# A change to a kernel

A Trainium2 kernel in raw Bass. Each change is traced through the code before it is run; then its result is given, and at the end why.

## The inputs

The reference program's inputs, by name, type and shape:

~~~text
L0_attn_a_x: float32 [8, 512, 128]
L0_attn_a_w_qkv: float32 [384, 128]
L0_attn_a_b_qkv: float32 [384]
L0_attn_a_w_out: float32 [128, 128]
L0_attn_a_b_out: float32 [128]
L0_attn_b_Wq: float32 [128, 128]
L0_attn_b_Wk: float32 [128, 128]
L0_attn_b_Wv: float32 [128, 128]
L0_attn_b_Wo: float32 [128, 128]
L0_ffn_w_gate: int32 [384, 128]
L0_ffn_w_up: int32 [384, 128]
L0_ffn_w_down: int32 [128, 384]
~~~

## The kernel

This version passes the check below. Parts that the changes do not touch are left out, as marked.

~~~python
import math
from contextlib import ExitStack
import concourse.bass as bass
from concourse import mybir
ALU = mybir.AluOpType
ACT = mybir.ActivationFunctionType
F32 = mybir.dt.float32
BF16 = mybir.dt.bfloat16
I32 = mybir.dt.int32
AX_X = mybir.AxisListType.X
P = 128
EPS = 1e-5
NEG = -1e30
QSCALE = 8.0 ** -0.5
CLIP = 1e-8
LOG_CLIP = math.log(CLIP)
DMA = 16
def hybrid_block(nc, x, w_qkv, b_qkv, w_out, b_out, wq_b, wk_b, wv_b, wo_b, w_gate, w_up, w_down, out):
    B, T, D = x.shape
    H, HD = 16, D // 16
    NT = T // P
    FC = w_gate.shape[0] // P
    RATIO = min(8, max(1, T // 64))
    L = T // RATIO
    GPT = P // RATIO
    HH = min(128, int(T * 0.1))
    NK = L + HH
    HPO = H // 2
    assert D == P and T == 512 and NK <= P
    Q_PART = (0, 0, 1, 1, 0, 2)
    K_PART = (0, 1, 0, 1, 2, 0)
    NPAIR = len(Q_PART)
    AL = 4
    A_SC = AL + NPAIR * HD
    A_MX = A_SC + 3
    B_SC = NPAIR * HD
    B_MX = B_SC + 3
    TILES = (((0, 0),), ((1, 0), (3, T - P)), ((2, 0),))
    WIDTH = (T, T, T - 2 * P)
    with ExitStack() as ctx:
        def sb(name, shape, dt=F32):
            return ctx.enter_context(nc.sbuf_tensor(name, shape, dt))
        def sem(name):
            return ctx.enter_context(nc.semaphore(name))
        bank = [ctx.enter_context(nc.psum_tensor(f"bank{i}", [P, 512], F32)) for i in range(8)]
# ... lines 46 to 83 left out
        k_stacks = sb("k_stacks", [P, H, T], BF16)
        qst = [q_stacks[64 * s:64 * s + 64, :, :] for s in range(2)]
        kst = [k_stacks[64 * s:64 * s + 64, :, :] for s in range(2)]
        nm = [sb(f"nm{s}", [P, NT, H]) for s in range(2)]
        qsm = sb("qsm", [64, H, T], BF16)
# ... lines 89 to 91 left out
        vA = sb("vA", [P, NT, H, HD + 1])
        pT = [sb(f"pT{i}", [P, sum(WIDTH)]) for i in range(2)]
        rzo = [sb(f"rzo{s}", [P, HPO, NT]) for s in range(2)]
        o = [sb(f"o{s}", [P, NT, P]) for s in range(2)]
# ... lines 96 to 118 left out
        NE = 8
        E = setup[:, :].rearrange("p (n t) -> p n t", n=NE)
        alibi = sb("alibi", [1, AL + 1, T], BF16)
        junk = sb("junk", [P, T])
        spare = sb("spare", [P, 1])
        nmB = sb("nmB", [P, H, NT])
        Z = sb("Z", [P, H, NT])
        lnZ = sb("lnZ", [P, H, NT])
        thr = sb("thr", [P, H, NT])
        acc = sb("acc", [P, H, NT])
# ... lines 129 to 139 left out
        sel = sb("sel", [P, NT, HH])
        kcat = sb("kcat", [P, NK])
        krest = sb("krest", [P, NK])
        kcp = sb("kcp", [P, 3, NK], BF16)
        kcst = sb("kcst", [64, H, NK], BF16)
        vcat = sb("vcat", [P, H, HD])
        vsm = sb("vsm", [P, H, HD + 1])
        p2 = [sb(f"p2_{i}", [P, T]) for i in range(2)]
        part_dram = [nc.dram_tensor(f"part_dram{s}", [B, P, 2, 3, T], BF16, kind="Internal").ap() for s in range(2)]
        x2_dram = nc.dram_tensor("x2_dram", [B, T, D], F32, kind="Internal").ap()
        nm_dram = [nc.dram_tensor(f"nm_dram{s}", [H, 3, T], BF16, kind="Internal").ap() for s in range(2)]
        kcp_dram = nc.dram_tensor("kcp_dram", [P, 3, NK], BF16, kind="Internal").ap()
# ... lines 152 to 188 left out
        s_mrow = [sem(f"maxima_rows_loaded{s}") for s in range(2)]
        s_s2 = [sem(f"scores_minus_max{s}") for s in range(2)]
        s_p = [sem(f"probabilities{s}") for s in range(2)]
        s_pv = [sem(f"heads_weighted{s}") for s in range(2)]
        s_rzo = [sem(f"sums_inverted{s}") for s in range(2)]
        s_o = [sem(f"heads_normalised{s}") for s in range(2)]
# ... lines 195 to 217 left out
        s_rden = sem("compressed_denominators_inverted")
        s_cat = sem("compressed_in_place")
        s_bs = sem("full_scores")
        s_bm = sem("full_maxima")
        s_be = sem("full_exponentials")
        s_bz = sem("full_log_sums")
        s_bt = sem("clip_thresholds")
        s_bn = sem("entropy_sums")
        s_brz = sem("full_sums_inverted")
        s_bi = sem("influences")
        s_imp = sem("importance_steps")
        s_dg = sem("importance_diagonals")
# ... lines 230 to 237 left out
        PT_AT = {0: 0, 1: T, 3: T + T - P, 2: 2 * T}
        def stack_rows(st_, j, base):
            return st_[base + j * HD:base + (j + 1) * HD, :, :]
        with nc.Block() as block:
            @block.sync
            def _(sp):
# ... lines 244 to 262 left out
                for r in range(AL):
                    sp.dma_start(qst[0][r:r + 1, :, :], q_rows[r].broadcast_to([1, H, T])).then_inc(s_rows, DMA)
                    sp.dma_start(kst[0][r:r + 1, :, :], k_rows[r].broadcast_to([1, H, T])).then_inc(s_rows, DMA)
                for r in range(3):
                    sp.dma_start(kst[0][A_SC + r:A_SC + r + 1, :, :], ones_row).then_inc(s_rows, DMA)
                    sp.dma_start(kcst[B_SC + r:B_SC + r + 1, :, :],
                                 alibi[:, AL:AL + 1, 0:NK].broadcast_to([1, H, NK])).then_inc(s_rows, DMA)
                sp.wait_ge(s_rows, (2 * AL + 6) * DMA)
            @block.gpsimd
# ... lines 272 to 307 left out
            def _(act):
                act.preload_act_table_set("natural_log_exp_and_others")
                for n, dst in enumerate((wqkvT[:, 0:P], wqkvT[:, P:2 * P], wqkvT[:, 2 * P:3 * P], woutT[:, :])):
                    act.wait_ge(s_wtr, n + 1)
                    act.activation(dst, bank[n][:, 0:P], ACT.Copy).then_inc(s_wev, 1)
                for i, w in enumerate((wgT, wuT, wdT)):
                    for c in range(FC):
                        n = 4 + i * FC + c
                        act.wait_ge(s_wtr, n + 1)
                        act.activation(w[:, c, :], bank[n % 8][:, 0:P], ACT.Copy).then_inc(s_wev, 1)
            @block.vector
            def _(dve):
                dve.wait_ge(s_const, 3)
                dve.tensor_copy(iota_f[:, :], iota_i[:, :]).then_inc(s_cdve, 1)
                dve.tensor_copy(alibi[:, 0:AL, :], alibi_i[:, :, :]).then_inc(s_cdve, 1)
                dve.wait_ge(s_w, 14 * DMA)
                dve.tensor_scalar(bqs[:, :], bqk[:, 0:1], QSCALE, None, ALU.mult).then_inc(s_cdve, 1)
                dve.tensor_scalar(wfp[:, :, :], wint[:, :, :], 1.0 / 127.0, None, ALU.mult).then_inc(s_wfp, 1)
            @block.tensor
            def _(pe):
                pe.wait_ge(s_const, 3)
                pe.wait_ge(s_w, 14 * DMA)
                for n in range(4):
                    pe.transpose(bank[n][:, 0:P], wload[:, n, :], identf[:, :]).then_inc(s_wtr, 1)
                pe.wait_ge(s_wfp, 1)
                for i in range(3):
                    for c in range(FC):
                        n = 4 + i * FC + c
                        if n >= 8:
                            pe.wait_ge(s_wev, n - 7)
                        pe.transpose(bank[n % 8][:, 0:P], wfp[:, i, c * P:(c + 1) * P], identf[:, :]).then_inc(s_wtr, 1)
                pe.wait_ge(s_wev, 4 + 3 * FC)
        RING = (bank[0], bank[1], bank[2], bank[6])
        RN = len(RING)
        INFL_AT = HPO * NT * (HD + 1)
        NMAIN = NT * H
        infl_ps = bank[5][:, INFL_AT:INFL_AT + NMAIN]
        A2_AT = 8
        S2_AT = 42
        def a2_tiles(n):
            return [u for u in range(3 * H) if A2_AT + (2 * u) // 3 == n]
        def s1_heads(n):
            return range(2 * n, 2 * n + 2) if n < H // 2 else ()
        def s2_heads(n):
            return range(2 * (n - S2_AT), 2 * (n - S2_AT) + 2) if S2_AT <= n < S2_AT + H // 2 else ()
        CAUSAL = (((3, 0),), ((0, 0), (2, P)), ((1, 0),))
        def one_pass(i, a, p, m, s):
            with nc.Block() as block:
                @block.sync
                def _(sp):
                    if p:
                        sp.dma_start(xs[0][:, :, :],
                                     x[bass.ds(i + 1, 1), :, :].rearrange("a (t p) d -> p (a t) d", p=P)
                                     ).then_inc(s_xin, DMA)
                    if s:
                        for j, pt in enumerate(Q_PART):
                            sp.dma_start(qsm[j * HD:(j + 1) * HD, :, :],
                                         part_dram[1][bass.ds(i - 2, 1), :, 0, pt, :].rearrange(
                                             "a (h d) t -> (a d) h t", d=HD)).then_inc(s_qsm, DMA)
                        sp.dma_start(x2s[:, :, :],
                                     x2_dram[bass.ds(i - 2, 1), :, :].rearrange("a (t p) d -> p (a t) d", p=P)
                                     ).then_inc(s_x2ld, DMA)
                        sp.wait_ge(s_ka, 2)
                        sp.wait_ge(s_kp, 2)
                        sp.dma_start(kcp_dram, kcp[:, :, :]).then_inc(s_kd, DMA)
                        sp.wait_ge(s_kd, DMA)
                        for j, pt in enumerate(K_PART):
                            sp.dma_start(stack_rows(kcst, j, 0),
                                         kcp_dram[:, pt, :].rearrange("(h d) t -> d h t", d=HD)).then_inc(s_kc, DMA)
                    if m:
                        sp.wait_ge(s_hi[1], 4)
                        sp.wait_ge(s_rest[1], 4)
# ... lines 380 to 382 left out
                        sp.wait_ge(s_pd[1], DMA)
                        for k, (stk, parts) in enumerate(((qst[1], Q_PART), (kst[1], K_PART))):
                            for j, pt in enumerate(parts):
                                sp.dma_start(stack_rows(stk, j, 0),
                                             part_dram[1][bass.ds(i - 1, 1), :, k, pt, :].rearrange(
                                                 "a (h d) t -> (a d) h t", d=HD)).then_inc(s_stack[1], DMA)
                    def max_rows(s_, stk, base):
                        sp.wait_ge(s_mp[s_], 2)
                        sp.dma_start(nm_dram[s_], nmp[s_][:, :, :]).then_inc(s_nd[s_], DMA)
                        sp.wait_ge(s_nd[s_], DMA)
                        sp.dma_start(stk[base:base + 3, :, :], nm_dram[s_].rearrange("h r t -> r h t")
                                     ).then_inc(s_mrow[s_], DMA)
                    if a:
                        max_rows(0, qst[0], A_SC)
                    if s:
                        max_rows(1, qsm, B_SC)
                    if a:
                        sp.wait_ge(s_xr[2], 1)
                        sp.dma_start(x2_dram[bass.ds(i, 1), :, :].rearrange("a (t p) d -> p (a t) d", p=P),
                                     xs[2][:, :, :]).then_inc(s_x2st, DMA)
                    if p:
# ... lines 404 to 407 left out
                        if a:
                            sp.wait_ge(s_s2[0], 3 * H)
                        for k, (stk, parts) in enumerate(((qst[0], Q_PART), (kst[0], K_PART))):
                            for j, pt in enumerate(parts):
                                sp.dma_start(stack_rows(stk, j, AL),
# ... lines 413 to 424 left out
                def _(pool):
                    def ln(u):
                        pool.wait_ge(s_mv[u], 1)
                        pool.tensor_tensor(ve[u][:, :], mv[u][:, :, 1], eps[:, :], ALU.add).then_inc(s_ve[u], 1)
                        pool.wait_ge(s_ve[u], 1)
                        pool.tensor_tensor(rstd[u][:, :], ve[u][:, :], neghalf[:, :], ALU.pow).then_inc(s_rs[u], 1)
                    def rests(k):
                        pool.wait_ge(s_hi[k], 1)
                        for c in range(2):
                            if c:
                                pool.wait_ge(s_hi[k], 2)
                            pool.tensor_tensor(rest[k][:, c, :], qf[k][:, c, :], part[k][:, c, 0, :], ALU.subtract
                                               ).then_inc(s_rest[k], 1)
                    def lows(k):
                        for c in range(2):
                            pool.wait_ge(s_hi[k], 3 + c)
                            pool.tensor_tensor(part[k][:, c, 2, :], rest[k][:, c, :], part[k][:, c, 1, :],
                                               ALU.subtract).then_inc(s_rest[k], 1)
                    def max_rest(k):
                        pool.wait_ge(s_ma[k], 2)
                        pool.tensor_tensor(nmr[k][:, :], nmf[k][:, :], nmp[k][:, 0, :], ALU.subtract
                                           ).then_inc(s_mp[k], 1)
                    def max_low(k):
                        pool.wait_ge(s_ma[k], 3)
                        pool.tensor_tensor(nmp[k][:, 2, :], nmr[k][:, :], nmp[k][:, 1, :], ALU.subtract
                                           ).then_inc(s_mp[k], 1)
# ... lines 451 to 455 left out
                    if m:
# ... lines 457 to 459 left out
                        for c in range(2):
                            pool.wait_ge(s_vt[1], c + 1)
                            pool.tensor_tensor(kw[:, c, :, :], ktok[:, c, :, :], ktok[:, c, :, :], ALU.mult
                                               ).then_inc(s_sq, 1)
                    for n in range(NMAIN):
                        if m:
                            h, t = n // NT, n % NT
                            pool.wait_ge(s_bz, n + 1)
                            pool.tensor_tensor(thr[:, h, t:t + 1], lnZ[:, h, t:t + 1], nmB[:, h, t:t + 1],
                                               ALU.subtract).then_inc(s_bt, 1)
                        if a and n == 1:
# ... lines 471 to 495 left out
                def _(act):
                    def ln(u, ps):
                        act.wait_ge(s_xt[u], 1)
                        act.activation(xnT[u // 2][:, :], ps[:, :], ACT.Copy).then_inc(s_xe[u], 1)
                    def qk(k, c, ps):
                        act.wait_ge(s_proj[k], c + 1)
                        if k == 0 and c == 0 and m:
                            act.wait_ge(s_rest[1], 4)
                        if k == 0:
                            act.activation(qf[k][:, c, :], ps[:, :], ACT.Identity,
                                           bias=bqk[:, 1:2] if c else bqs[:, 0:1],
                                           scale=1.0 if c else QSCALE).then_inc(s_qf[k], 1)
                        else:
                            act.activation(qf[k][:, c, :], ps[:, :], ACT.Copy, scale=1.0 if c else QSCALE
                                           ).then_inc(s_qf[k], 1)
                    def high(k, c):
                        act.wait_ge(s_qf[k], c + 1)
                        if k == 0 and c == 0 and m:
                            act.wait_ge(s_pd[1], DMA)
                        act.activation(part[k][:, c, 0, :], qf[k][:, c, :], ACT.Copy).then_inc(s_hi[k], 1)
                    def mid(k, c):
                        act.wait_ge(s_rest[k], c + 1)
                        act.activation(part[k][:, c, 1, :], rest[k][:, c, :], ACT.Copy).then_inc(s_hi[k], 1)
                    def max_high(k):
                        act.wait_ge(s_mt[k], 1)
                        act.activation(nmf[k][:, :], bank[7][0:H, :], ACT.Copy).then_inc(s_ma[k], 1)
                        act.wait_ge(s_ma[k], 1)
                        act.activation(nmp[k][:, 0, :], nmf[k][:, :], ACT.Copy).then_inc(s_ma[k], 1)
                    def max_mid(k):
                        act.wait_ge(s_mp[k], 1)
                        act.activation(nmp[k][:, 1, :], nmr[k][:, :], ACT.Copy).then_inc(s_ma[k], 1)
                    def out_t(k, ps):
                        act.wait_ge(s_ot[k], 1)
                        act.activation(oT[k][:, :], ps[:, :], ACT.Copy).then_inc(s_oe[k], 1)
                    def gate(k, c, ps):
                        act.wait_ge(s_g[k], c + 1)
                        act.activation(gated[:, k, c, :], ps[:, :], ACT.Copy).then_inc(s_gc[k], 1)
                    def silu(k):
                        act.wait_ge(s_gc[k], FC)
                        act.activation(gated[:, k, :, :], gated[:, k, :, :], ACT.Silu).then_inc(s_sil[k], 1)
                        act.preload_act_table_set("natural_log_exp_and_others")
                    if s:
                        act.activation(kcp[:, 0, :], kcat[:, :], ACT.Copy).then_inc(s_ka, 1)
                        act.activation(vsm[0:NK, :, 0:HD], vcat[0:NK, :, :], ACT.Copy).then_inc(s_vs, 1)
                        act.wait_ge(s_kp, 1)
                        act.activation(kcp[:, 1, :], krest[:, :], ACT.Copy).then_inc(s_ka, 1)
                    if m:
                        ln(2, bank[6])
                        qk(1, 0, bank[6])
                        qk(1, 1, bank[6])
                        high(1, 0)
                        high(1, 1)
                        act.wait_ge(s_proj[1], 3)
                        act.activation(ktok[:, 0, :, :].rearrange("p t d -> p (t d)"), bank[6][:, :], ACT.Copy
                                       ).then_inc(s_vt[1], 1)
                        mid(1, 0)
                        act.wait_ge(s_proj[1], 4)
                        act.activation(ktok[:, 1, :, :].rearrange("p t d -> p (t d)"), bank[6][:, :], ACT.Copy
                                       ).then_inc(s_vt[1], 1)
                        mid(1, 1)
                        act.wait_ge(s_n2, 2)
                        act.activation(nln[:, :, :, :], ncl[:, :, :, :], ACT.Ln).then_inc(s_root, 1)
                        act.wait_ge(s_root, 1)
                        act.activation(nroot[:, :, :, :], nln[:, :, :, :], ACT.Exp, scale=0.5).then_inc(s_root, 1)
                        for c in range(2):
                            act.wait_ge(s_nnm, c + 1)
                            act.activation(ew[:, c, :], bank[6][0:H, :], ACT.Exp, bias=nnm[:, c:c + 1],
                                           accum_out=zw[:, c:c + 1]).then_inc(s_ew, 1)
                        for c in range(2):
                            act.wait_ge(s_ew, c + 1)
                            act.wait_ge(s_rzw, c + 1)
                            act.activation(ew[:, c, :], ew[:, c, :], ACT.Copy, scale=rzw[:, c:c + 1]
                                           ).then_inc(s_wn, 1)
                        act.wait_ge(s_wt, 1)
                        act.activation(wt[:, :, :, :].rearrange("p i t h -> p (i t h)"), bank[6][:, 0:2 * NT * H],
                                       ACT.Copy).then_inc(s_wte, 1)
                        act.wait_ge(s_wte, 1)
                        act.activation(wrep[:, :, :].rearrange("p t (h d) -> p (t h) d", d=HD),
                                       wt[:, 0, :, :].rearrange("p t (h a) -> p (t h) a", a=1).broadcast_to(
                                           [P, NT * H, HD]), ACT.Copy).then_inc(s_wrep, 1)
                    for n in range(NMAIN):
                        if m:
                            h, t = n // NT, n % NT
                            act.wait_ge(s_bm, n + 1)
                            if n >= NE:
                                act.wait_ge(s_bn, n - NE + 1)
                                act.wait_ge(s_bi, h - 1)
                            act.activation(E[:, n % NE, :], RING[n % RN][:, :], ACT.Exp, bias=nmB[:, h, t:t + 1],
                                           accum_out=Z[:, h, t:t + 1]).then_inc(s_be, 1)
                            act.wait_ge(s_be, n + 1)
                            act.activation(lnZ[:, h, t:t + 1], Z[:, h, t:t + 1], ACT.Ln, scale=CLIP
                                           ).then_inc(s_bz, 1)
                        if a:
                            if n == 0:
                                max_high(0)
                            if n == 1:
                                max_mid(0)
                            for u in a2_tiles(n):
                                h, c = u // 3, u % 3
                                if h >= 2:
                                    act.wait_ge(s_pv[0], h - 1)
                                act.wait_ge(s_s2[0], u + 1)
                                act.activation(pT[h % 2][:, c * T:c * T + WIDTH[c]], bank[3 + u % 2][:, 0:WIDTH[c]],
                                               ACT.Exp).then_inc(s_p[0], 1)
                        if s:
                            if n == 9:
                                max_high(1)
                            if n == 10:
                                max_mid(1)
                            for h in s2_heads(n):
                                if h >= 2:
                                    act.wait_ge(s_pv[1], h - 1)
                                act.wait_ge(s_s2[1], h + 1)
                                act.activation(p2[h % 2][0:NK, :], bank[3 + h % 2][0:NK, :], ACT.Exp
                                               ).then_inc(s_p[1], 1)
                        if a:
                            if n == 42:
                                out_t(0, bank[7])
                            if n == 47:
                                ln(1, bank[7])
                            if 48 <= n < 48 + FC:
                                gate(0, n - 48, bank[7])
                            if n == 48 + FC:
                                silu(0)
                        if s:
                            if n == 52:
                                out_t(1, bank[3])
                            if n == 56:
                                ln(3, bank[3])
                            if 57 <= n < 57 + FC:
                                gate(1, n - 57, bank[3])
                            if n == 57 + FC:
                                silu(1)
                        if p:
                            if n == 57:
                                ln(0, bank[7])
                            if n == 58:
                                qk(0, 0, bank[7])
                            if n == 59:
                                qk(0, 1, bank[7])
                                high(0, 0)
                            if n == 60:
                                high(0, 1)
                            if n == 61:
                                mid(0, 0)
                            if n == 62:
                                mid(0, 1)
                @block.vector
                def _(dve):
                    def stats(u):
                        for t in range(NT):
                            last = dve.bn_stats(st[u][:, t, :], (xs[0], xs[1], xs[2], xs[3])[u][:, t, :])
                        last.then_inc(s_st[u], 1)
                        dve.wait_ge(s_st[u], 1)
                        for t in range(NT):
                            last = dve.bn_aggr(mv[u][:, t, :], st[u][:, t, :])
                        last.then_inc(s_mv[u], 1)
                    def normalise(u):
                        dve.wait_ge(s_rs[u], 1)
                        if u == 0 and a:
                            dve.wait_ge(s_xt[1], 1)
                        if u == 3 and m:
                            dve.wait_ge(s_xt[2], 1)
                        for t in range(NT):
                            last = dve.tensor_scalar(xn[u // 2][:, t, :], xs[u][:, t, :], mv[u][:, t, 0:1],
                                                     rstd[u][:, t:t + 1], ALU.subtract, ALU.mult)
                        last.then_inc(s_xn[u], 1)
                    def causal_maxima(h):
                        for c, parts in enumerate(CAUSAL):
                            u = 3 * h + c
                            dve.wait_ge(s_s1[0], u + 1)
                            for t, at in parts:
                                last = dve.tensor_reduce(nm[0][:, t, h:h + 1],
                                                         bank[3 + u % 2][:, at:at + (t + 1) * P], AX_X, ALU.max,
                                                         negate=True)
                            last.then_inc(s_m1[0], 1)
                    def norm_heads(k, half):
                        dve.wait_ge(s_pv[k], (half + 1) * HPO)
                        ps = bank[5][:, 0:INFL_AT].rearrange("p (h t e) -> p h t e", h=HPO, t=NT)
                        dve.reciprocal(rzo[k][:, :, :], ps[:, :, :, HD]).then_inc(s_rzo[k], 1)
                        dve.wait_ge(s_rzo[k], half + 1)
                        for t in range(NT):
                            last = dve.tensor_tensor(
                                o[k][:, t, half * HPO * HD:(half + 1) * HPO * HD].rearrange("p (h d) -> p h d", d=HD),
                                ps[:, :, t, 0:HD], rzo[k][:, :, t:t + 1].broadcast_to([P, HPO, HD]), ALU.mult)
                        last.then_inc(s_o[k], 1)
                    def residual(u, ps, written, before):
                        dve.wait_ge(written, 1)
                        dve.tensor_tensor(xs[u][:, :, :].rearrange("p t d -> p (t d)"), ps[:, :],
                                          before[:, :, :].rearrange("p t d -> p (t d)"), ALU.add
                                          ).then_inc(s_xr[u], 1)
                    def hidden(k, c, ps):
                        dve.wait_ge(s_g[k], FC + c + 1)
                        dve.wait_ge(s_sil[k], 1)
                        dve.tensor_tensor(gated[:, k, c, :], ps[:, :], gated[:, k, c, :], ALU.mult
                                          ).then_inc(s_hid[k], 1)
                    def entropy(n):
                        h, t = n // NT, n % NT
                        if n:
                            dve.wait_ge(s_bn, n)
                        dve.wait_ge(s_bt, n + 1)
                        dve.scalar_tensor_tensor(out=junk[:, :], in0=RING[n % RN][:, :], scalar=thr[:, h, t:t + 1],
                                                 in1=E[:, n % NE, :], op0=ALU.max, op1=ALU.mult,
                                                 accum_out=acc[:, h, t:t + 1]).then_inc(s_bn, 1)
                        if t == NT - 1:
                            dve.reciprocal(rz[:, h, :], Z[:, h, :]).then_inc(s_brz, 1)
# ... lines 702 to 745 left out
                    if m:
# ... lines 747 to 754 left out
                        if s:
                            dve.wait_ge(s_kp, 1)
                            dve.wait_ge(s_vs, 1)
                        dve.tensor_tensor(kcat[:, 0:L], bank[6][:, 0:L], rden[:, :], ALU.mult).then_inc(s_cat, 1)
                        dve.tensor_tensor(vcat[0:L, :, :],
                                          bank[6][0:L, 2 * P:3 * P].rearrange("p (h d) -> p h d", d=HD),
                                          vrden[:, :].rearrange("p (h a) -> p h a", a=1).broadcast_to([L, H, HD]),
                                          ALU.mult).then_inc(s_cat, 1)
                    for n in range(NMAIN):
                        if m:
                            h, t = n // NT, n % NT
                            dve.wait_ge(s_bs, n + 1)
                            dve.tensor_reduce(nmB[:, h, t:t + 1], RING[n % RN][:, :], AX_X, ALU.max, negate=True
                                              ).then_inc(s_bm, 1)
                            if n >= 2:
                                entropy(n - 2)
                        if s:
                            for h in s1_heads(n):
                                dve.wait_ge(s_s1[1], h + 1)
                                dve.tensor_reduce(nm[1][:, :, h], bank[3 + h % 2][:, 0:NT * NK].rearrange(
                                    "p (t k) -> p t k", t=NT), AX_X, ALU.max, negate=True).then_inc(s_m1[1], 1)
                        if a:
# ... lines 777 to 807 left out
                        if p:
# ... lines 809 to 813 left out
                            if n == 60:
                                dve.wait_ge(s_proj[0], 3)
                                if a:
                                    dve.wait_ge(s_pv[0], H)
                                for t in range(NT):
                                    last = dve.tensor_tensor(
# ... lines 820 to 823 left out
                    if m:
                        entropy(NMAIN - 2)
                        entropy(NMAIN - 1)
                        dve.wait_ge(s_bn, NMAIN)
                        dve.wait_ge(s_brz, H)
                        dve.tensor_tensor(t1[:, :, :], acc[:, :, :], rz[:, :, :], ALU.mult).then_inc(s_imp, 1)
# ... lines 830 to 836 left out
                        dve.tensor_reduce(own[:, :], t3[:, :, :].rearrange("p h t -> p t h"), AX_X, ALU.add
                                          ).then_inc(s_imp, 1)
                        dve.wait_ge(s_bi, H)
                        dve.tensor_reduce(infl[:, :], infl_ps.rearrange("p (h t) -> p t h", t=NT), AX_X, ALU.add
                                          ).then_inc(s_imp, 1)
# ... lines 842 to 849 left out
                    if m:
                        dve.wait_ge(s_rb, 1)
                        for t in range(NT):
                            dve.tensor_scalar(E[:, t, 0:T - t * P], bank[6][:, t * P:T], imp[:, t:t + 1], None,
                                              ALU.is_gt, ALU.add, accum_out=cnt[:, 0, t:t + 1])
                            dve.scalar_tensor_tensor(out=E[:, 4, t * P:(t + 1) * P],
                                                     in0=bank[6][:, t * P:(t + 1) * P], scalar=imp[:, t:t + 1],
                                                     in1=tri[:, :], op0=ALU.is_equal, op1=ALU.mult,
                                                     accum_out=cnt[:, 1, t:t + 1])
                            if t:
                                last = dve.tensor_scalar(E[:, 4 + t, 0:t * P], bank[6][:, 0:t * P],
                                                         imp[:, t:t + 1], None, ALU.is_ge, ALU.add,
                                                         accum_out=cnt[:, 2, t:t + 1])
                            else:
                                dve.memset(cnt[:, 2, 0:1], 0.0)
# ... lines 865 to 874 left out
                        dve.wait_ge(s_gat, 1)
                        dve.tensor_copy(kcat[:, L:NK], bank[6][:, 0:HH])
                        dve.tensor_copy(vcat[L:NK, :, :], bank[6][L:NK, P:2 * P].rearrange("p (h d) -> p h d", d=HD))
                @block.tensor
                def _(pe):
                    def ln(u, ps):
                        pe.wait_ge(s_xn[u], 1)
                        for t in range(NT):
                            last = pe.transpose(ps[:, t * P:(t + 1) * P], xn[u // 2][:, t, :], identf[:, :])
                        last.then_inc(s_xt[u], 1)
                    def channels_by(w, k, u, ps):
                        pe.matmul(ps[:, :], w, xnT[u // 2][:, :], start=True, stop=True).then_inc(s_proj[k], 1)
                    def tokens_by(w, k, u, ps):
                        for t in range(NT):
                            last = pe.matmul(ps[:, t * P:(t + 1) * P], xnT[u // 2][:, t * P:(t + 1) * P], w,
                                             start=True, stop=True)
                        last.then_inc(s_proj[k], 1)
                    def causal_scores(h):
                        for c, parts in enumerate(CAUSAL):
                            u = 3 * h + c
                            if u >= 2:
                                pe.wait_ge(s_m1[0], u - 1)
                            for t, at in parts:
                                pe.matmul(bank[3 + u % 2][:, at:at + (t + 1) * P],
                                          qst[0][0:A_SC, h, t * P:(t + 1) * P], kst[0][0:A_SC, h, 0:(t + 1) * P],
                                          start=True, stop=True)
                                last = pe.matmul(bank[3 + u % 2][:, at + t * P:at + (t + 1) * P], identb[:, :],
                                                 maskqk[:, :], start=False, stop=True, skip_group_check=True)
                            last.then_inc(s_s1[0], 1)
                    def transpose_max(k):
                        for t in range(NT):
                            last = pe.transpose(bank[7][0:H, t * P:(t + 1) * P], nm[k][:, t, :], identf[:, :])
                        last.then_inc(s_mt[k], 1)
                    def causal_minus_max(u):
                        h, parts = u // 3, TILES[u % 3]
                        if u >= 2:
                            pe.wait_ge(s_p[0], u - 1)
                        elif s:
                            pe.wait_ge(s_m1[1], H)
                        for k, at in parts:
                            w = T - k * P
                            pe.matmul(bank[3 + u % 2][:, at:at + w], kst[0][0:A_MX, h, k * P:(k + 1) * P],
                                      qst[0][0:A_MX, h, k * P:T], start=True, stop=True)
                            last = pe.matmul(bank[3 + u % 2][:, at:at + P], identb[:, :], maskkq[:, :],
                                             start=False, stop=True, skip_group_check=True)
                        last.then_inc(s_s2[0], 1)
                    def weigh(h):
                        pe.wait_ge(s_p[0], 3 * h + 3)
                        if h == HPO:
                            pe.wait_ge(s_o[0], 1)
                        for t in range(NT):
                            c = ((h % HPO) * NT + t) * (HD + 1)
                            for k in range(t + 1):
                                at = PT_AT[k] + (t - k) * P
                                last = pe.matmul(bank[5][:, c:c + HD + 1], pT[h % 2][:, at:at + P], vA[:, k, h, :],
                                                 start=(k == 0), stop=(k == t))
                        last.then_inc(s_pv[0], 1)
                    def weigh_hh(h):
                        pe.wait_ge(s_p[1], h + 1)
                        if h == 0 and a:
                            pe.wait_ge(s_o[0], 2)
                        if h == HPO:
                            pe.wait_ge(s_o[1], 1)
                        for t in range(NT):
                            c = ((h % HPO) * NT + t) * (HD + 1)
                            last = pe.matmul(bank[5][:, c:c + HD + 1], p2[h % 2][0:NK, t * P:(t + 1) * P],
                                             vsm[0:NK, h, :], start=True, stop=True)
                        last.then_inc(s_pv[1], 1)
                    def influence(h, tiles, n):
                        pe.wait_ge(s_brz, h + 1)
                        if a and n > 25:
                            pe.wait_ge(s_o[0], 2 if n > 40 else 1)
                        if s and n > 46:
                            pe.wait_ge(s_o[1], 2 if n > 49 else 1)
                        for k in tiles:
                            for t in range(NT):
                                last = pe.matmul(infl_ps[:, h * NT + k:h * NT + k + 1],
                                                 E[:, (h * NT + t) % NE, k * P:(k + 1) * P], rz[:, h, t:t + 1],
                                                 start=(t == 0), stop=(t == NT - 1))
                        if tiles[-1] == NT - 1:
                            last.then_inc(s_bi, 1)
                    def transpose_out(k, ps):
                        pe.wait_ge(s_o[k], 2)
                        for t in range(NT):
                            last = pe.transpose(ps[:, t * P:(t + 1) * P], o[k][:, t, :], identf[:, :])
                        last.then_inc(s_ot[k], 1)
                    def project_out(k, w, ps):
                        pe.wait_ge(s_oe[k], 1)
                        for t in range(NT):
                            last = pe.matmul(ps[:, t * P:(t + 1) * P], oT[k][:, t * P:(t + 1) * P], w,
                                             start=True, stop=True)
                        last.then_inc(s_op[k], 1)
                    def gate(k, c, ps):
                        if c:
                            pe.wait_ge(s_gc[k], c)
                        else:
                            pe.wait_ge(s_xe[2 * k + 1], 1)
                        pe.matmul(ps[:, :], wgT[:, c, :], xnT[k][:, :], start=True, stop=True).then_inc(s_g[k], 1)
                    def up(k, c, ps):
                        if c:
                            pe.wait_ge(s_hid[k], c)
                        else:
                            pe.wait_ge(s_gc[k], FC)
                        pe.matmul(ps[:, :], wuT[:, c, :], xnT[k][:, :], start=True, stop=True).then_inc(s_g[k], 1)
                    def down(k, ps):
                        pe.wait_ge(s_hid[k], FC)
                        for t in range(NT):
                            for c in range(FC):
                                last = pe.matmul(ps[:, t * P:(t + 1) * P], gated[:, k, c, t * P:(t + 1) * P],
                                                 wdT[:, c, :], start=(c == 0), stop=(c == FC - 1))
                        last.then_inc(s_dn[k], 1)
                    for h in range(H):
                        if a:
                            causal_scores(h)
                        if not m:
                            continue
                        if h == 0:
# ... lines 992 to 1005 left out
                                pe.wait_ge(s_ew, 1)
                            else:
                                pe.wait_ge(s_vt[1], 2)
                                pe.wait_ge(s_nrm, 1)
                            for t in range(NT):
                                last = pe.transpose(bank[6][0:H, t * P:(t + 1) * P], nrm[:, c, t, :], identf[:, :])
                            last.then_inc(s_nt, 1)
                        if h == 13:
                            pe.wait_ge(s_ew, 2)
                            pe.wait_ge(s_wn, 2)
                            for c in range(2):
                                for t in range(NT):
                                    at = (c * NT + t) * H
                                    last = pe.matmul(bank[6][:, at:at + H], ew[:, c, t * P:(t + 1) * P],
                                                     identf[0:H, 0:H], start=True, stop=True)
                            last.then_inc(s_wt, 1)
                        if h == 15:
                            pe.wait_ge(s_wte, 1)
                            pe.wait_ge(s_kw, 1)
                            pe.wait_ge(s_wrep, 1)
                            for t in range(NT):
                                own_g = group[:, t, t * GPT:(t + 1) * GPT]
                                pe.matmul(bank[6][:, t * GPT:(t + 1) * GPT], kw[:, 0, t, :], own_g, start=True,
                                          stop=True)
                                pe.matmul(bank[6][:, L + t * GPT:L + (t + 1) * GPT], wrep[:, t, :], own_g,
                                          start=True, stop=True)
                            for t in range(NT):
                                pe.matmul(bank[6][0:L, 2 * P:3 * P], group[:, t, :], kw[:, 1, t, :], start=(t == 0),
                                          stop=(t == NT - 1))
                            for t in range(NT):
                                last = pe.matmul(bank[6][0:L, 3 * P:3 * P + H], group[:, t, :], wt[:, 1, t, :],
                                                 start=(t == 0), stop=(t == NT - 1))
                            last.then_inc(s_cmp, 1)
                    if m:
                        pe.wait_ge(s_stack[1], 2 * NPAIR * DMA)
                    for n in range(NMAIN):
                        if m:
                            h, t = n // NT, n % NT
                            if n >= RN:
                                pe.wait_ge(s_bn, n - RN + 1)
                            elif RING[n] is bank[6]:
                                pe.wait_ge(s_cat, 2)
                            pe.matmul(RING[n % RN][:, :], qst[1][0:B_SC, h, t * P:(t + 1) * P],
                                      kst[1][0:B_SC, h, :], start=True, stop=True).then_inc(s_bs, 1)
                            if h and t >= 2:
                                influence(h - 1, (0, 1) if t == 2 else (2, 3), n)
                        if a and n == 0:
                            pe.wait_ge(s_m1[0], 3 * H)
                            transpose_max(0)
                        if s:
                            for h in s1_heads(n):
                                if h >= 2:
                                    pe.wait_ge(s_m1[1], h - 1)
                                else:
                                    pe.wait_ge(s_kc, NPAIR * DMA)
                                    pe.wait_ge(s_qsm, NPAIR * DMA)
                                    if a:
                                        pe.wait_ge(s_m1[0], 3 * H)
                                for t in range(NT):
                                    last = pe.matmul(bank[3 + h % 2][:, t * NK:(t + 1) * NK],
                                                     qsm[0:B_SC, h, t * P:(t + 1) * P], kcst[0:B_SC, h, :],
                                                     start=True, stop=True)
                                last.then_inc(s_s1[1], 1)
                            if n == 9:
                                pe.wait_ge(s_m1[1], H)
                                if a:
                                    pe.wait_ge(s_ma[0], 1)
                                transpose_max(1)
                        if a:
                            if n == A2_AT:
                                pe.wait_ge(s_mrow[0], DMA)
                            for u in a2_tiles(n):
                                causal_minus_max(u)
                                if u % 3 == 2 and u > 2:
                                    weigh(u // 3 - 1)
                            if n == 40:
                                weigh(H - 1)
                        if s:
                            if n == S2_AT:
                                pe.wait_ge(s_mrow[1], DMA)
                                if a:
                                    pe.wait_ge(s_p[0], 3 * H)
                            for h in s2_heads(n):
                                if h >= 2:
                                    pe.wait_ge(s_p[1], h - 1)
                                pe.matmul(bank[3 + h % 2][0:NK, :], kcst[0:B_MX, h, :], qsm[0:B_MX, h, :],
                                          start=True, stop=True).then_inc(s_s2[1], 1)
                                if h:
                                    weigh_hh(h - 1)
# ... lines 1095 to 1140 left out
                    if m:
                        influence(H - 1, (0, 1, 2, 3), NMAIN)
                    if s:
                        down(1, bank[3])
                    if m:
# ... lines 1146 to 1154 left out
                        for t in range(NT):
                            last = pe.matmul(bank[6][L:NK, P:2 * P], sel[:, t, :], ktok[:, 1, t, :], start=(t == 0),
                                             stop=(t == NT - 1))
                        last.then_inc(s_gat, 1)
# ... lines 1159 to 1168 left out
_INS = ['L0_attn_a_x', 'L0_attn_a_w_qkv', 'L0_attn_a_b_qkv', 'L0_attn_a_w_out', 'L0_attn_a_b_out',
        'L0_attn_b_Wq', 'L0_attn_b_Wk', 'L0_attn_b_Wv', 'L0_attn_b_Wo',
        'L0_ffn_w_gate', 'L0_ffn_w_up', 'L0_ffn_w_down']
_OUTS = [((8, 512, 128), 'float32')]
def kernel(**inputs):
# ... lines 1174 to 1179 left out
    for name in _INS:
        a = _np.ascontiguousarray(inputs[name])
        arrays[f"in_{name}_dram"] = a
        args.append(nc.dram_tensor(f"in_{name}_dram", a.shape, _mybir.dt.from_np(a.dtype), kind="ExternalInput").ap())
    for i, (shape, dtype) in enumerate(_OUTS):
        dt = _mybir.dt.from_np(_np.dtype(dtype))
        args.append(nc.dram_tensor(f"out_{i}_dram", shape, dt, kind="ExternalOutput").ap())
# ... lines 1187 to 1191 left out
~~~

## The check

Each version is built for the chip and then run in the instruction-level simulator with its race detector on. The run must end, and the outputs must be finite and agree with the reference within bounds. A version can fail by a data race, a semaphore race, a deadlock, NaN or inf, wrong values, a read of memory that it has not written, or a refusal by the build. The simulator fills memory that was never written with NaN and refuses most reads of bytes that still belong to an earlier tile.

## Change 1, to the kernel above

~~~diff
--- before.py
+++ after.py
@@ -341,6 +341,7 @@
         RN = len(RING)
         INFL_AT = HPO * NT * (HD + 1)
         NMAIN = NT * H
+        LEAD = 1
         infl_ps = bank[5][:, INFL_AT:INFL_AT + NMAIN]
         A2_AT = 8
         S2_AT = 42
@@ -574,6 +575,29 @@
                                        wt[:, 0, :, :].rearrange("p t (h a) -> p (t h) a", a=1).broadcast_to(
                                            [P, NT * H, HD]), ACT.Copy).then_inc(s_wrep, 1)
                     for n in range(NMAIN):
+                        if a:
+                            if n == 0:
+                                max_high(0)
+                            if n == 2:
+                                max_mid(0)
+                            for u in a2_tiles(n):
+                                h, c = u // 3, u % 3
+                                if h >= 2:
+                                    act.wait_ge(s_pv[0], h - 1)
+                                act.wait_ge(s_s2[0], u + 1)
+                                act.activation(pT[h % 2][:, c * T:c * T + WIDTH[c]], bank[3 + u % 2][:, 0:WIDTH[c]],
+                                               ACT.Exp).then_inc(s_p[0], 1)
+                        if s:
+                            if n == 9:
+                                max_high(1)
+                            if n == 11:
+                                max_mid(1)
+                            for h in s2_heads(n):
+                                if h >= 2:
+                                    act.wait_ge(s_pv[1], h - 1)
+                                act.wait_ge(s_s2[1], h + 1)
+                                act.activation(p2[h % 2][0:NK, :], bank[3 + h % 2][0:NK, :], ACT.Exp
+                                               ).then_inc(s_p[1], 1)
                         if m:
                             h, t = n // NT, n % NT
                             act.wait_ge(s_bm, n + 1)
@@ -585,29 +609,6 @@
                             act.wait_ge(s_be, n + 1)
                             act.activation(lnZ[:, h, t:t + 1], Z[:, h, t:t + 1], ACT.Ln, scale=CLIP
                                            ).then_inc(s_bz, 1)
-                        if a:
-                            if n == 0:
-                                max_high(0)
-                            if n == 1:
-                                max_mid(0)
-                            for u in a2_tiles(n):
-                                h, c = u // 3, u % 3
-                                if h >= 2:
-                                    act.wait_ge(s_pv[0], h - 1)
-                                act.wait_ge(s_s2[0], u + 1)
-                                act.activation(pT[h % 2][:, c * T:c * T + WIDTH[c]], bank[3 + u % 2][:, 0:WIDTH[c]],
-                                               ACT.Exp).then_inc(s_p[0], 1)
-                        if s:
-                            if n == 9:
-                                max_high(1)
-                            if n == 10:
-                                max_mid(1)
-                            for h in s2_heads(n):
-                                if h >= 2:
-                                    act.wait_ge(s_pv[1], h - 1)
-                                act.wait_ge(s_s2[1], h + 1)
-                                act.activation(p2[h % 2][0:NK, :], bank[3 + h % 2][0:NK, :], ACT.Exp
-                                               ).then_inc(s_p[1], 1)
                         if a:
                             if n == 42:
                                 out_t(0, bank[7])
@@ -953,6 +954,14 @@
                                                  start=(t == 0), stop=(t == NT - 1))
                         if tiles[-1] == NT - 1:
                             last.then_inc(s_bi, 1)
+                    def full_scores(n):
+                        h, t = n // NT, n % NT
+                        if n >= RN:
+                            pe.wait_ge(s_bn, n - RN + 1)
+                        elif RING[n] is bank[6]:
+                            pe.wait_ge(s_cat, 2)
+                        pe.matmul(RING[n % RN][:, :], qst[1][0:B_SC, h, t * P:(t + 1) * P],
+                                  kst[1][0:B_SC, h, :], start=True, stop=True).then_inc(s_bs, 1)
                     def transpose_out(k, ps):
                         pe.wait_ge(s_o[k], 2)
                         for t in range(NT):
@@ -1038,15 +1047,13 @@
                             last.then_inc(s_cmp, 1)
                     if m:
                         pe.wait_ge(s_stack[1], 2 * NPAIR * DMA)
+                        for n in range(LEAD):
+                            full_scores(n)
                     for n in range(NMAIN):
                         if m:
+                            if n + LEAD < NMAIN:
+                                full_scores(n + LEAD)
                             h, t = n // NT, n % NT
-                            if n >= RN:
-                                pe.wait_ge(s_bn, n - RN + 1)
-                            elif RING[n] is bank[6]:
-                                pe.wait_ge(s_cat, 2)
-                            pe.matmul(RING[n % RN][:, :], qst[1][0:B_SC, h, t * P:(t + 1) * P],
-                                      kst[1][0:B_SC, h, :], start=True, stop=True).then_inc(s_bs, 1)
                             if h and t >= 2:
                                 influence(h - 1, (0, 1) if t == 2 else (2, 3), n)
                         if a and n == 0:
~~~

### Trace

1. Hunks in order.
 - `LEAD = 1` is a new constant.
 - The ACT loop moves its `a` part (`max_high(0)`, `max_mid(0)`, `pT` exponentials from bank 3/4, `s_p[0]`) and its `s` part (`max_high(1)`, `max_mid(1)`, `p2`, `s_p[1]`) ahead of the `m` part. `max_mid` goes from n = 1 to 2 and from n = 10 to 11.
 - The old copies are removed.
 - The PE gains `full_scores(n)`, touching RING banks, `s_bn`, `s_cat` and `s_bs`.
 - The PE primes score 0, then issues score n + 1 at the top of trip n.

2. Counts of scores. The priming loop gives 0. Trips 0 to 62 give 1 to 63, and trip 63 is stopped by `n + LEAD < NMAIN`. That makes 64 increments of `s_bs` in ascending order, so DVE's `wait_ge(s_bs, n + 1)` still names score n. `full_scores` computes its own h and t from its argument; trip n then sets h, t again for `influence(h - 1, ...)`. On ACT the moved code sets h, but the `m` part after it reassigns `h, t = n // NT, n % NT` before use.

3. Ring reuse. Is bank (n+1)%4 free when score n + 1 is written? `pe.wait_ge(s_bn, n - RN + 1)` with argument 10 asks for 7, which is entropy(6), the last user of bank 2 (10 % 4 = 2, 6 % 4 = 2). Entropy(6) waited for `s_bt` 7, which followed `s_bz` 7 and so exp(6). The reduce of 6 fed exp(6) through `s_bm`. All three readers are finished. Last case: score 63 waits for 60, entropy(59), bank 6. The condition depends on the score number, so moving the call does not weaken it.

4. First use of the ring. Scores 0, 1, 2 have no bank wait, and each pass is a new Block. Score 3 uses bank 6 and takes the `elif` with `s_cat` 2, the DVE reads of the compressed sums. It now issues in trip 2, but those DVE instructions precede the DVE loop and wait for nothing in trips 0 to 2.

5. Is there a cycle through the earlier `s_bn` wait? PE trip n now needs entropy(n - 3), which DVE runs in trip n - 1 before that trip's tail. It therefore needs DVE tails through n - 2, where before it needed tails through n - 3. A DVE tail k closes if it needs at most PE tail k + 1. Printed case: `s1_heads` in DVE trip k needs PE tail k. At n = 60, `s_proj[0]` 3 has its producer in omitted lines; so do the trips of `norm_heads`.

6. Bounds on `norm_heads(0, 0)`. Tile 26 is at 8 + 52//3 = 25, so `weigh(7)` is PE tail 25. Influence in trip 26 waits for `s_o[0]` 1. PE has issued scores through 27 by then, so DVE can reach trip 26, one score more than before. Entropy(24) in DVE 26 needs exp(24), whose `s_bi` 5 is from influence(4), PE trip 23. No cycle for placement in 25 or 26. The same holds for trips 40 to 42.

7. `max_mid(0)`. Pool's `max_rest` sits behind `pool.wait_ge(s_bz, n + 1)`, and `if a and n == 1` suggests trip 1 (body omitted). At ACT trip 1 ahead of exp(1) this would be a ring of waits. The change puts it at trip 2, after exp(1) and ln(1) raised `s_bz` to 2. Pool then reaches `max_rest`, and ACT's wait for `s_mp[0]` 1 is met. Even if Pool waits for `s_ma[0]` 3 in the same trip, ACT gives it at the head of trip 2.

8. `max_mid(1)` at trip 11 is the same shape: exp(10) and ln(10) come first, so a Pool step in trip 10 is reachable. Does PE need the row sooner? `s_mrow[1]` is waited for only at n = 42. `s_mrow[0]` is waited for at n = 8; ACT trips 2 to 7 run without tile work, so `max_low(0)` is reachable if its Pool trip is at most 7. That line is left out.

9. `max_high(0)` now holds back exp(0). It waits for `s_mt[0]`, from PE trip 0 after score 1; that waits only for `s_m1[0]` 48. Score 1 has no wait. `max_high(1)` holds back exp(9): PE trip 9 first issues score 10 with `s_bn` 7. Entropy(6) is DVE trip 8 and needs exp(6), already behind ACT. `s_m1[1]` 16 comes from DVE trip 7. Both close without exp(9).

10. Tile exponentials ahead of exp(n). Trip 8: tile 0 needs `s_s2[0]` 1 from PE tail 8, reached after score 9 (`s_bn` 6, entropy(5), DVE 7). Middle: `weigh(8)` at tile 29, trip 27, needs `s_p[0]` 27 and `s_o[0]` 1, both earlier. Tile 47 is trip 39. ACT's `s_pv[0]` h - 1 is `weigh(h - 2)`, issued with tile 3h - 1, before tile 3h. Nothing here needs exp(n) of the same trip; the score wait of PE trip n reaches back only to exp(n - 3).

11. Second attention, trips 42 to 49. At trip 46 head 9 leads to `weigh_hh(8)`, waiting for `s_p[1]` 9 and `s_o[1]` 1. Head 8's exponential is at ACT's head of trip 46, behind exp(45) only, which needs reduce 45. A DVE norm in trip 46 needs score 46 and entropy(44), both available. ACT late tails (`out_t`, `gate`, `silu`) keep their place after the `m` part. A late ACT tail k delays exp(k + 1), which PE needs for score k + 5 in trip k + 4, so the score waits leave PE tails through k + 3 reachable.

12. E slots. exp(n) keeps `s_bn` n - 7 and `s_bi` h - 1. For n = 8, h = 2, influence(0) ends in PE trip 7, whose score 8 needs only entropy(4). Slot contents are read before being overwritten. `pT`, `p2`, bank 3/4 and bank 7 keep their semaphores, and ACT order among those writes is unchanged. The skill's PSUM page asks for guards by bank × quadrant; each score has a whole bank and `start=True`, so no new bank sharing appears.

13. Passes without `m`: ACT does any moved work in the same relative order, Pool skips `s_bz`, and PE skips the scores. `max_mid` at 2 and 11 still precedes rows needed at 8 and 42.

14. Weighing. No printed wait closes into a ring, and no access loses its ordering. The riskiest new access is the early write of score n + 1 into its RING bank; `pe.wait_ge(s_bn, n - RN + 1)` inside `full_scores` closes it. Remaining doubt is a deadlock through omitted Pool or DVE trips. The forecast is a pass.

Verdict before the run: it passes the check (chance of passing: 88 in 100).

### Result

The version passed the check.

## Why change 1 passed

A near version deadlocked:

~~~text
DeadlockException: Deadlock detected!
simulate(): machine quiescent with 68 timeline(s) still parked — deadlock:
  core 0 I-1364: parked on SemWait { wait: SyncWait { sync_type: semaphore, id: 173, ant_name: Some("maxima_pool_steps0"), wait_mode: sem_ge_imm, wait_value: Some(2), wait_reg: None }, receive_overhead_ns: 0 }
  core 0 I-1409: parked on SemWait { wait: SyncWait { sync_type: semaphore, id: 222, ant_name: Some("full_log_sums"), wait_mode: sem_ge_imm, wait_value: Some(2), wait_reg: None }, receive_overhead_ns: 35 }
[cut]
~~~

From that version to this one:

~~~diff
--- before.py
+++ after.py
@@ -579,5 +579,5 @@
                             if n == 0:
                                 max_high(0)
-                            if n == 1:
+                            if n == 2:
                                 max_mid(0)
                             for u in a2_tiles(n):
@@ -591,5 +591,5 @@
                             if n == 9:
                                 max_high(1)
-                            if n == 10:
+                            if n == 11:
                                 max_mid(1)
                             for h in s2_heads(n):
~~~

The place most easily broken is `max_mid(0)`, which the change moves ahead of the full-score exponential. It waits with `act.wait_ge(s_mp[k], 1)` for Pool's `max_rest`. Pool's loop begins each `m` trip with `pool.wait_ge(s_bz, n + 1)`, and `if a and n == 1` points to `max_rest` there (its body is left out).

The line that keeps it right is `if n == 2:`. By then ACT has issued exp(1) and the `ACT.Ln` that raises `s_bz` to 2, so Pool passes its wait.

The near version has `if n == 1:`. ACT then waits for Pool before exp(1), and Pool waits for the log sum that follows exp(1). The message shows Pool's side: I-1409 parked on `full_log_sums` at 2. I-1364, parked on `maxima_pool_steps0` at 2, is likely the sync engine in `max_rows`, a victim. ACT's own wait is not in the printed part. The rule comes from the code and message: a wait may not stand ahead of the increment that its producer needs. In the passing kernel, `max_mid(0)` at `n == 1` was safe because it followed `ACT.Ln` of that trip.

`n == 11` avoids the same shape for `max_mid(1)`; a fault there alone was not run. The early scores keep `pe.wait_ge(s_bn, n - RN + 1)`, which counts by score.

The trace in hindsight. The forecast was right. Step 7 decided it: it placed a ring of waits at trip 1 and closed it at trip 2, as the near version's message bears out. Steps 5, 6, 8 and 11 rested partly on left-out Pool and DVE trips, and step 7 read the Pool trip from `if a and n == 1`. The pass settles the doubts about `max_low(0)` by trip 7 and the `norm_heads` trips for this simulator run, not for the chip.

To carry over. When work on an in-order engine is moved ahead of an instruction in a loop trip, check whether its producer on another engine first waits in that trip for the instruction now behind it; if so, with the producer left where it is, the wait has to stay behind that instruction, in the same trip or in a later one.
